# A change to a kernel

A Trainium2 kernel in raw Bass. Each change is traced through the code before it is run; then its result is given, and at the end why.

## The inputs

From the reference program:

~~~python
kernel_name = 'mk_xattn_seq_d4_seqx_r2_4c1af9'
~~~

The reference program's inputs, by name, type and shape:

~~~text
x: float32 [8, 512, 512]
ctx_2048: float32 [8, 512, 1024]
mask_S_fk1: float32 [512]
mask_S_fk0: float32 [512]
L0_xattn_Wq: float32 [512, 1024]
L0_xattn_Wk: float32 [1024, 1024]
L0_xattn_Wv: float32 [1024, 1024]
L0_xattn_Wo: float32 [1024, 512]
L0_xattn_bo: float32 [512]
L0_xattn_token_indices_A: int32 [2]
L0_xattn_token_indices_B: int32 [2]
L1_xattn_wq: float32 [512, 512]
L1_xattn_wk: float32 [1024, 128]
L1_xattn_wv: float32 [1024, 128]
L1_xattn_wo: float32 [512, 512]
L1_xattn_norm_w: float32 [512]
L2_xattn_wq: float32 [512, 512]
L2_xattn_wk: float32 [1024, 128]
L2_xattn_wv: float32 [1024, 128]
L2_xattn_wo: float32 [512, 512]
L2_xattn_norm_w: float32 [512]
L3_xattn_wq: float32 [512, 512]
L3_xattn_wk: float32 [1024, 128]
L3_xattn_wv: float32 [1024, 128]
L3_xattn_wo: float32 [512, 512]
L3_xattn_norm_w: float32 [512]
~~~

## The kernel

This version passes the check below. Parts that the changes do not touch are left out, as marked.

~~~python
from contextlib import ExitStack, contextmanager
import concourse.bass as bass
from concourse import mybir
P = 128
W = 512
F32 = mybir.dt.float32
F32R = mybir.dt.float32r
I32 = mybir.dt.int32
ALU = mybir.AluOpType
ACT = mybir.ActivationFunctionType
AX = mybir.AxisListType
B = 8
C = 512
CT = 1024
S = 512
# ... lines 16 to 20 left out
KT = S // P
QT = S // P
CK = C // P
EPS = 1e-5
SUPPRESS = 20.0
DMA = 16
# ... lines 27 to 30 left out
def project_contexts(nc, ctx_t, wk, wv, k_scratch, v_scratch, first, bias, bias_rows):
# ... lines 32 to 37 left out
    PAIRS = B // 2
# ... lines 39 to 46 left out
    with ExitStack() as mem:
        def sb(n, shape, dt):
            return mem.enter_context(nc.sbuf_tensor(f"{name}_{n}", shape, dt))
        def sem(n):
            return mem.enter_context(nc.semaphore(f"{name}_{n}"))
        w_hi = sb("w_hi", [P, KC, PROJ], F32R)
        w_lo = sb("w_lo", [P, KC, PROJ], F32R)
        c_hi = [sb(f"c_hi{i}", [P, KC, S], F32R) for i in range(2)]
        c_lo = [sb(f"c_lo{i}", [P, KC, S], F32R) for i in range(2)]
        raw = [sb(f"raw{i}", [P, 2 * S], F32) for i in range(RAW)]
        out = [sb(f"out{i}", [P, 2, W], F32R) for i in range(2)]
        PER = S // P
# ... lines 59 to 69 left out
        ps = mem.enter_context(nc.psum_tensor(f"{name}_ps", [P, BANKS, W], F32))
        raw_in = [sem(f"raw_in{i}") for i in range(RAW)]
        w_rounded = sem("w_rounded")
        w_split = sem("w_split")
# ... lines 74 to 93 left out
        def start_place(kind, i):
            at = START.index((kind, i))
# ... lines 96 to 115 left out
        def weights_behind(bb, par, n, last):
            if isinstance(bb, int) and bb == 0 and par == 0 and 0 <= n < KB - EARLY:
                return EARLY + n
            return KB + n if last and par == 1 and n >= 0 else None
        block = mem.enter_context(nc.Block())
        @block.gpsimd
        def _(pool):
            for credit in (*k_stored, *v_stored):
                pool.sem_inc(credit, 1)
            pool.iota(key_i[:, :], pattern=[[1, PER]], base=0, channel_multiplier=PER).then_inc(key_made, 1)
        @block.sync
        def _(sp):
# ... lines 128 to 135 left out
            for at, (kind, i) in enumerate(START):
                if at >= RAW:
                    before, j = START[at - RAW]
                    sp.wait_ge(c_split if before == "c" else w_split, j + 1)
# ... lines 140 to 143 left out
            def load_c_behind(b, place, j):
                sp.wait_ge(w_split, EARLY)
                sp.wait_ge(c_split, place * NCH + j - 1)
                load_c(b, place, j)
            def keys(bb, last):
                for par in range(2):
                    b = bb * 2 + par
                    for n in range(KB):
# ... lines 152 to 155 left out
                        if n in CHUNK_AT:
                            load_c_behind(0 if last and par == 1 else b + 1, b + 1, CHUNK_AT[n])
                        w = weights_behind(bb, par, n, last)
                        if w is not None:
                            sp.wait_ge(w_split, w)
                            load_w(w)
            def values(bb, last):
                for par in range(2):
                    b = bb * 2 + par
                    for n in range(VB):
# ... lines 166 to 169 left out
                        if n in CHUNK_AT and not (last and par == 1):
                            load_c_behind(b + 1, B + b + 1, CHUNK_AT[n])
                        if last and par == 1 and n == 0:
# ... lines 173 to 176 left out
                        if last and (par, n) in FIRST_AT:
                            i = FIRST_AT[par, n]
                            slot, count = f_place(i)
                            sp.wait_ge(f_split if i else w_split, i if i else 2 * KB)
# ... lines 181 to 194 left out
        def _(act):
# ... lines 196 to 208 left out
            def keys(bb, last):
                for par in range(2):
                    b = bb * 2 + par
                    for n in range(KB):
# ... lines 213 to 216 left out
                        w = weights_behind(bb, par, n - 1, last)
# ... lines 218 to 221 left out
            def values(bb, last):
                for par in range(2):
                    b = bb * 2 + par
                    for n in range(VB):
# ... lines 226 to 229 left out
                        if n in CHUNK_AT and not (last and par == 1):
                            round_c(B + b + 1, 1 - par, CHUNK_AT[n])
                        if last and (par, n - 1) in FIRST_AT:
# ... lines 233 to 243 left out
        def _(dve):
            def rest_w(n):
                slot, count = w_place(n)
                dve.wait_ge(w_rounded, n + 1)
                dve.tensor_tensor(columns(w_lo, n % KB), raw[slot].rearrange("p (k n) -> p k n", k=KC),
                                  as_f32(columns(w_hi, n % KB)), ALU.subtract).then_inc(w_split, 1)
# ... lines 250 to 259 left out
            def keys(bb, last):
                for par in range(2):
                    b = bb * 2 + par
                    for n in range(KB):
# ... lines 264 to 267 left out
                        w = weights_behind(bb, par, n - 1, last)
# ... lines 269 to 272 left out
            def values(bb, last):
                for par in range(2):
                    b = bb * 2 + par
                    for n in range(VB):
                        if n in CHUNK_AT and not (last and par == 1):
                            rest_c(B + b + 1, 1 - par, CHUNK_AT[n])
                        if last and (par, n - 1) in FIRST_AT:
# ... lines 280 to 285 left out
            def make_bias():
# ... lines 287 to 300 left out
                then(dve.tensor_scalar(tok_w[:, :], tok[:, :], 0.0, float(S), ALU.is_lt, ALU.mult))
# ... lines 302 to 315 left out
        def _(pe):
# ... lines 317 to 319 left out
            def keys(bb, last):
                for par in range(2):
                    b = bb * 2 + par
                    for n in range(KB):
                        m = par * KB + n
                        behind(k_taken, b * KB + n, 2 if m < 2 else BANKS)
                        for k in range(KC):
                            if n == 0 and k % 2 == 0:
                                pe.wait_ge(c_split, b * NCH + k // 2 + 1)
                            if k == 0:
                                pe.wait_ge(w_split, n + 1)
# ... lines 331 to 334 left out
            def values(bb, last):
                for par in range(2):
                    b = bb * 2 + par
                    for n in range(VB):
                        w, t, c0 = width(n), n % KT, n // KT * W
                        if isinstance(b, int) and b == 0 and n < BANKS:
                            pe.wait_ge(k_taken, B * KB - BANKS + n + 1)
                        else:
                            behind(v_taken, b * VB + n, BANKS)
                        if t == 0:
                            pe.wait_ge(w_split, KB + (c0 + w) // P)
                        for k in range(KC):
                            if n == 0 and k % 2 == 0:
                                pe.wait_ge(c_split, (B + b) * NCH + k // 2 + 1)
# ... lines 349 to 355 left out
class Kind:
    def __init__(self, layers, inner, head, shared_kv):
        self.layers = layers
        self.d = head
        self.T = inner // P
        self.H = P // head
        self.shared = shared_kv
        self.PASS = 4 * head // P
        self.NS = self.H // 2 * KT
        self.M = self.H * QT
        self.KHEADS = 1 if shared_kv else self.H
        assert self.M == 2 * self.NS and self.T % RING == 0
RING = 4
AHEAD = 3
def attention_layers(nc, name, kind, x_in, x_out, k_scratch, v_scratch, wq, wo, shared, norm_w=None,
                     bias=None):
    L, d, T, H, NS, M, PASS = kind.layers, kind.d, kind.T, kind.H, kind.NS, kind.M, kind.PASS
    N = L * B
    has_norm = norm_w is not None
    scale = d ** -0.5
# ... lines 376 to 382 stand in the diff
    PLACES = (10, 10, M, M, 12) if has_norm else (M,) * T + (0,)
    FIRST = [sum(PLACES[:t]) for t in range(T + 1)]
    PERIOD = T * M
    assert sum(PLACES) == PERIOD
    XT = CK if has_norm else CK // 2
    XC = CK // XT
# ... lines 389 to 395 stand in the diff
    with ExitStack() as mem:
        def sb(n, shape, dt):
            return mem.enter_context(nc.sbuf_tensor(f"{name}_{n}", shape, dt))
        def sem(n):
            return mem.enter_context(nc.semaphore(f"{name}_{n}"))
        wq_hi, wq_lo = (w[:, :, 0:T * P] for w in shared["wq"])
# ... lines 402 to 408 stand in the diff
        a_hi = sb("a_hi", [P, T, S], F32R)
        a_lo = sb("a_lo", [P, T, S], F32R)
        q_ops = sb("q_ops", [P, RING, H, PASS, S], F32R)
        k_ops = sb("k_ops", [P, RING, kind.KHEADS, PASS, S], F32R)
        v = sb("v", [P, KT, P], F32)
        probs = sb("probs", [P, NS, 2, S], F32)
        sums = sb("sums", [P, H // 2, 2, S], F32)
        stage = sb("stage", [P, 2, S], F32)
        results = sb("results", [P, RES, S], F32) if has_norm else stage
        max_cols = sb("max_cols", [P, 2, P + QT], F32)
        ident = sb("ident", [P, P], F32)
        ones = sb("ones", [P, P if has_norm else d], F32)
        if has_norm:
            w_raw = sb("w_raw", [P, 1, 4 * W], F32)
            qf = sb("qf", [P, S], F32)
            inv = sb("inv", [P, S], F32)
            sq = sb("sq", [P, CK, S], F32)
# ... lines 426 to 432 stand in the diff
        TURNB, QB = 2, 5
        if has_norm:
            MAXB = (4, 7, 5, 4, 7, 5, 4, 7, 4, 7) + (3 * (4, 7, 5) + (4,)) + (5 * (7, 4, 5) + (7,)) \
                + (5 * (4, 7, 5) + (4,)) + 4 * (7, 4, 5)
        else:
            MAXB = T * (4, 7, 5, 4, 7, 5, 4, 7)
        TAKEN_AT = {FIRST[t] + MAXB[FIRST[t]:].index(QB): t for t in range(T + 1) if PLACES[t]}
        SUMB = OUTB
        OB = (0, 1, 3, 2)
# ... lines 442 to 445 left out
        w_in = [sem(f"w_in{i}") for i in range(2)]
        nw_in = sem("nw_in")
        w_rounded = sem("w_rounded")
        w_split = sem("w_split")
        x_in_s = sem("x_in")
        x_hi_done = sem("x_hi_done")
        x_split = sem("x_split")
        sq_step = sem("sq_step")
        ssum_done = sem("ssum_done")
        ms_step = sem("ms_step")
# ... lines 456 to 480 left out
        stored = [sem(f"stored{i}") for i in range(RES)]
        def bank(i):
            return ps[:, i, :]
        def q_bank(t, early):
            return bank((QB, TURNB, OUTB)[t] if early else QB)
# ... lines 486 to 491 left out
        def max_place(it, p):
            u, n = divmod(LEAD + p, M)
            return it + u // T, u % T, n
        def k_head(h):
            return 0 if kind.shared else h
# ... lines 497 to 500 left out
        WCH = 2 * T * P * CK // (4 * W)
        HALF = WCH // 2
        def chunk(w, c):
            src = w.rearrange("(k p) n -> p k n", p=P)
            n = src.shape[1] // HALF
            return src[:, (c % HALF) * n:(c % HALF + 1) * n, :]
        def raw_chunk(c, slot):
            n = (CK if c < HALF else T) // HALF
            return w_raw[:, slot, :].rearrange("p (k n) -> p k n", k=n), range((c % HALF) * n, (c % HALF + 1) * n)
        block = mem.enter_context(nc.Block())
        X0 = P - d
        @block.sync
        def _(sp):
            def load_k(it, t, n=None):
                s = t % RING
                b, l = (0, 0) if n is None else (n % B, n // B)
                for i, part in enumerate((0, 1, 0)):
                    at = (i * d) % P
                    dst = as_f32(k_ops[at:at + d, s, :, (i * d) // P, :])
                    if kind.shared:
                        src = k_scratch[b, INNER0 // P + l, part][t * d:(t + 1) * d, :]
                        src = src.rearrange("(h p) s -> p h s", h=1)
                    else:
                        src = k_scratch[b, t, part].rearrange("(h p) s -> p h s", h=H)
                    sp.dma_start(dst, src).then_inc(k_in[s], DMA)
            def load_q(it, t):
                s = t % RING
                sp.wait_ge(q_lo, it * T + t + 1)
                for h in range(H):
                    for i, part in enumerate((qn_lo, qn_hi, qn_hi)):
                        at = (i * d) % P
                        sp.dma_start(as_f32(q_ops[at:at + d, s, h, (i * d) // P, :]),
                                     as_f32(part[h * d:(h + 1) * d, :])).then_inc(q_in[s], DMA)
            def load_v(t, n=None):
                b, l = (0, 0) if n is None else (n % B, n // B)
                src = v_scratch[b].rearrange("k p n -> p k n")
                if kind.shared:
                    sp.dma_start(v[:, :, :], src[:, :, bass.ds(INNER0 + l * KV, KV)]).then_inc(v_in, DMA)
                else:
                    sp.dma_start(v[:, :, :], src[:, :, t * P:(t + 1) * P]).then_inc(v_in, DMA)
            def load_x(b):
# ... lines 542 to 556 stand in the diff
                q_rows = as_f32(q_ops[:, :, :, PASS - 1, :]).rearrange("p s h n -> p (s h) n")
                k_rows = as_f32(k_ops[:, :, :, PASS - 1, :]).rearrange("p s h n -> p (s h) n")
                sp.wait_ge(consts_v, 3)
                sp.dma_start(q_rows[BIAS:BIAS + 4], spread(0, 4)).then_inc(rows_set, DMA)
                sp.wait_ge(consts, 3)
# ... lines 562 to 581 stand in the diff
                    sp.wait_ge(scored, 1 + (it * T + t) * NS)
# ... lines 583 to 592 stand in the diff
                            sp.dma_start(w_raw[:, 0, :].rearrange("p (k n) -> p k n", k=CK),
                                         chunk(wq[nxt // B], 0)).then_inc(w_in[0], DMA)
                            sp.dma_start(nw[:, :], norm_w[nxt // B]).then_inc(nw_in, DMA)
                    if t == LOAD_AT and has_norm:
                        with sp.If(it % B == B - 1):
                            sp.wait_ge(w_split, 2 * (it // B) + 3)
                            sp.dma_start(w_raw[:, 0, :].rearrange("p (k n) -> p k n", k=T),
                                         chunk(wo[nxt // B], 1)).then_inc(w_in[0], DMA)
                    if t == T - 1:
                        src = x_in[it % B]
                        sp.wait_ge(added, CK + it * CK)
                        for o in range(RS):
                            sp.dma_start(x_res[:, o, :], src[o * P:(o + 1) * P, :]).then_inc(res_in[o], DMA)
                    if not kind.shared:
                        sp.wait_ge(pv, 1 + (it * T + t + 1) * KT)
                        load_v((t + 1) % T, it if t + 1 < T else nxt)
                    if t < T - 1:
                        load_q(it_q, t_q)
                if kind.shared:
                    sp.wait_ge(pv, 1 + (it + 1) * (T * KT))
                    load_v(0, nxt)
                load_q(it + 1, AHEAD - 1)
                for o in range(CK):
                    sp.wait_ge(added, CK + it * CK + o + 1)
                    sp.dma_start(x_out[it % B][o * P:(o + 1) * P, :], results[:, o % RES, :])\
                        .then_inc(stored[o % RES], DMA)
                    if o + RS < CK:
                        sp.dma_start(x_res[:, (o + RS) % RS, :],
                                     x_in[it % B][(o + RS) * P:(o + RS + 1) * P, :])\
                            .then_inc(res_in[(o + RS) % RS], DMA)
            for i in range(RES):
                sp.wait_ge(stored[i], 1 + N * UR * DMA)
            sp.wait_ge(x_in_s, (N + 1 + EARLIER) * DMA)
            if has_norm:
                sp.wait_ge(w_in[0], (2 * L + 2) * DMA)
                sp.wait_ge(nw_in, (L + 1) * DMA)
            for t in range(AHEAD):
                sp.wait_ge(k_in[t], ring_count(N, t) * (3 * DMA))
                sp.wait_ge(q_in[t], ring_count(N, t) * (3 * H * DMA))
            sp.wait_ge(v_in, (N + 1 if kind.shared else N * T + 1) * DMA)
        @block.gpsimd
        def _(pool):
# ... lines 635 to 644 stand in the diff
                               pattern=[[-1, P]], channel_multiplier=1).then_inc(consts, 1)
            if not has_norm:
                pool.wait_ge(consts, 2)
                pool.memset(as_f32(k_ops[X0:SHIFT, :, :, PASS - 1, :]), 0.0).then_inc(consts, 1)
                pool.wait_ge(consts, 3)
                pool.memset(as_f32(k_ops[SHIFT:P, :, :, PASS - 1, :]), 1.0).then_inc(consts, 1)
            def sum_squares(n):
                for k in range(1, CK):
                    pool.wait_ge(sq_step, n * SQ + k)
                    pool.tensor_tensor(sq[:, 0, :], sq[:, 0, :], sq[:, k, :], ALU.add).then_inc(sq_step, 1)
            def sum_probs(it, t):
                for i in range(1, max(PRE)):
                    for hp in (hp for hp in range(H // 2) if i < PRE[hp]):
                        n = i * (H // 2) + hp
                        if i > 1:
                            pool.wait_ge(summed, (it * T + t) * SUMS + n - H + 1)
                        pool.wait_ge(exped, (it * T + t) * NS + n + 1)
                        pool.tensor_tensor(sums[:, hp], (probs if i == 1 else sums)[:, hp], probs[:, n], ALU.add)\
                            .then_inc(summed, 1)
            def rest_q(it, t):
                if has_norm:
                    pool.wait_ge(q_hi, it * T + t + 1)
                    pool.tensor_tensor(qn_lo[:, :], qf[:, :], as_f32(qn_hi[:, :]), ALU.subtract).then_inc(q_lo, 1)
            def rest_output(it, t):
# ... lines 669 to 676 stand in the diff
                sum_squares(1)
            with pool.Fori(0, N) as it:
                for t in range(T):
                    sum_probs(it, t)
                    if t > 0:
                        rest_output(it, t - 1)
                    rest_q(*place(it, t + AHEAD))
                    if t == T - 1:
                        rest_output(it, t)
                    if has_norm and t == T - 1:
                        sum_squares(it + 2)
        @block.scalar
        def _(act):
            def round_chunk(c, slot, count, l=0):
                act.wait_ge(w_in[slot], count * DMA)
                raw, ks = raw_chunk(c, slot)
                if c < HALF and has_norm:
                    act.wait_ge(nw_in, (l + 1) * DMA)
                for i, k in enumerate(ks):
                    if c < HALF and has_norm:
                        ins = act.activation(wq_hi[:, k, :], raw[:, i, :], ACT.Copy, scale=nw[:, k:k + 1])
                    else:
                        ins = act.activation((wq_hi if c < HALF else wo_hi)[:, k, :], raw[:, i, :], ACT.Copy)
                ins.then_inc(w_rounded, 1)
            def round_x(n, c):
                act.wait_ge(x_in_s, (n + 1) * DMA)
                act.activation(x_hi[:, c * XT:(c + 1) * XT, :], x_raw[:, c * XT:(c + 1) * XT, :], ACT.Copy).then_inc(x_hi_done, 1)
            def squares(n):
                act.wait_ge(x_in_s, (n + 1) * DMA)
                act.activation(sq[:, :, :], x_raw[:, :, :], ACT.Square).then_inc(sq_step, 1)
            def inv_rms(n):
                act.wait_ge(ms_step, MS * (n + 1))
# ... lines 709 to 725 left out
                                         ps[32 * h:32 * h + 1, TURNB, :], ACT.Copy)
                ins.then_inc(shifted, 1)
            def take_denominators(it, t):
                act.wait_ge(den_done, it * T + t + 1)
                if not has_norm and t < 2:
                    act.wait_ge(stored[t], 1 + it * (2 * DMA))
                if t >= 2:
                    act.wait_ge(o_lo, it * T + t - 1)
                act.activation(stage[:, t % 2, :], bank(DENB), ACT.Copy).then_inc(den_taken, 1)
            def round_output(it, t):
# ... lines 736 to 751 stand in the diff
            with act.Fori(0, N) as it:
                for t in range(T):
                    for s in range(NS):
                        act.wait_ge(scored, 1 + (it * T + t) * NS + s + 1)
                        act.activation(probs[:, s], ps[:, 2 * (s % 2):2 * (s % 2) + 2, :], ACT.Exp)\
                            .then_inc(exped, 1)
                        if t == SPLIT_AT and s in ((3,) if has_norm else (0, 2)):
                            round_x(it + 1, 0 if has_norm else s // 2)
                        if has_norm and t == T - 1 and s == NS - 1:
                            squares(it + 2)
                        if has_norm and t == 1 and s == NS - 1:
                            act.wait_ge(q_taken, (it + 1) * T)
                            inv_rms(it + 1)
                        if has_norm and t > 0 and s == 1:
# ... lines 766 to 771 stand in the diff
                        if has_norm and t == SPLIT_AT and s == NS // 2:
                            with act.If(it % B == B - 1):
                                round_chunk(0, 0, 2 * (it // B) + 3, it // B + 1)
                    if has_norm:
                        take_denominators(it, t)
                    shift(*place(it, t + 1))
                    if not has_norm:
                        take_denominators(it, t)
                        round_q(*place(it, t + AHEAD))
                    if has_norm and t == T - 1:
                        round_q(*place(it, t + AHEAD))
# ... lines 783 to 785 left out
        def _(dve):
            dve.memset(max_cols[:, :, :], 0.0).then_inc(consts_v, 1)
            dve.memset(ones[:, :], 1.0).then_inc(consts_v, 1)
# ... lines 789 to 791 left out
            def rest_chunk(c, slot, count):
                dve.wait_ge(w_rounded, count)
                raw, ks = raw_chunk(c, slot)
                hi, lo = (wq_hi, wq_lo) if c < HALF else (wo_hi, wo_lo)
                for i, k in enumerate(ks):
                    if c < HALF and has_norm:
                        ins = dve.scalar_tensor_tensor(out=lo[:, k, :], in0=raw[:, i, :], scalar=nw[:, k:k + 1],
                                                       in1=as_f32(hi[:, k, :]), op0=ALU.mult, op1=ALU.subtract)
                    else:
                        ins = dve.tensor_tensor(lo[:, k, :], raw[:, i, :], as_f32(hi[:, k, :]), ALU.subtract)
                ins.then_inc(w_split, 1)
            def mean_square(n):
                dve.wait_ge(ssum_done, n + 1)
                dve.tensor_scalar(ms[:, 0, :], bank(SUMB), 1.0 / C, EPS, ALU.mult, ALU.add).then_inc(ms_step, 1)
            def invert_mean_square(n, i):
                w = S // PARTS
                if i == 0:
                    dve.wait_ge(ms_step, MS * n + 1)
                dve.reciprocal(ms[:, 1, i * w:(i + 1) * w], ms[:, 0, i * w:(i + 1) * w]).then_inc(ms_step, 1)
# ... lines 811 to 821 left out
            def reduce_max(it, p):
# ... lines 823 to 825 left out
                dve.tensor_reduce(max_cols[:, t % 2, col:col + 1], bank(max_bank(p)),
                                  AX.X, ALU.max, negate=True).then_inc(reduced, 1)
            def split_x(n, c):
                dve.wait_ge(x_hi_done, n * XC + c + 1)
                dve.tensor_tensor(x_lo[:, c * XT:(c + 1) * XT, :], x_raw[:, c * XT:(c + 1) * XT, :],
                                  as_f32(x_hi[:, c * XT:(c + 1) * XT, :]), ALU.subtract).then_inc(x_split, 1)
            def reciprocals(it, t, parts):
                n = S // PARTS
                for i in parts:
                    if i == 0:
                        dve.wait_ge(den_taken, 1 + it * T + t + 1)
                    den = stage[:, t % 2, :]
                    dve.reciprocal(stage[:, t % 2, i * n:(i + 1) * n], den[:, i * n:(i + 1) * n])\
                        .then_inc(recip_done, 1)
            def normalise(it, t):
# ... lines 841 to 847 stand in the diff
                    invert_mean_square(0, i)
# ... lines 849 to 856 stand in the diff
                dve.wait_ge(res_in[o % RS], (it * (CK // RS) + o // RS + 1) * DMA)
                dve.wait_ge(stored[o % RES], 1 + it * (UR * DMA) + o // RES * DMA)
                if has_norm:
                    ins = dve.tensor_tensor(results[:, o % RES, :], bank(OB[o]), x_res[:, o % RS, :], ALU.add)
                else:
                    ins = dve.scalar_tensor_tensor(out=results[:, o % RES, :], in0=bank(OB[o]),
                                                   scalar=bo_cols[:, o:o + 1], in1=x_res[:, o % RS, :],
                                                   op0=ALU.add, op1=ALU.add)
                ins.then_inc(added, 1)
            def grouped_tile(it, t):
                p, main = FIRST[t], (8, 10, M, M)[t]
                for i in range(main):
# ... lines 869 to 873 left out
                    if t == 0 and i == 4:
                        with dve.If(it % B == 0):
                            rest_chunk(1, 0, 2 * (it // B) + 2)
                    if t == SPLIT_AT and i == 6:
                        with dve.If(it % B == B - 1):
                            rest_chunk(0, 0, 2 * (it // B) + 3)
                    if t == SPLIT_AT and i == main - 1:
                        split_x(it + 1, 0)
                reciprocals(it, t, range(2))
                if t == 0:
                    reduce_max(it, p + main)
                reciprocals(it, t, range(2, 3))
                if t == 0:
                    reduce_max(it, p + main + 1)
                take_q(*place(it, t + AHEAD))
                reciprocals(it, t, range(3, PARTS))
            def head_tile(it, t):
                p = FIRST[t]
                for i in range(M - 2):
# ... lines 893 to 900 stand in the diff
                reduce_max(it, p + M - 1)
                reciprocals(it, t, range(3, PARTS))
                take_q(*place(it, t + AHEAD))
            for p in range(-LEAD, 0):
                reduce_max(0, p)
            with dve.Fori(0, N) as it:
                if has_norm:
                    mean_square(it + 1)
                for t in range(T):
                    if has_norm:
# ... lines 911 to 919 left out
                    add_result(it, 1)
                    for i in range(6, 9):
                        reduce_max(it, FIRST[T] + i)
                    add_result(it, 2)
                    for i in range(9, 12):
                        reduce_max(it, FIRST[T] + i)
                    add_result(it, 3)
                else:
                    for o in range(CK):
                        add_result(it, o)
# ... lines 930 to 941 stand in the diff
                    if t == 0 and k % XT == 0:
                        pe.wait_ge(x_split, it * XC + k // XT + 1)
                    for i, (w, x) in enumerate(((wq_hi, x_hi), (wq_hi, x_lo), (wq_lo, x_hi))):
                        last = pe.matmul(q_bank(t, early), w[:, k, t * P:(t + 1) * P], x[:, k, :],
                                         start=(k == 0 and i == 0), stop=(k == CK - 1 and i == 2))
                if CK - 1 in tiles:
                    last.then_inc(q_proj, 1)
            def maxima(it, p):
                it_m, t, n = max_place(it, p)
# ... lines 951 to 954 left out
                if p in TAKEN_AT:
                    pe.wait_ge(bank_q, it * T + TAKEN_AT[p] + AHEAD)
                if last_use(max_bank(p), p) >= -LEAD:
                    pe.wait_ge(reduced, max_count(it, last_use(max_bank(p), p)))
                pe.matmul(bank(max_bank(p)), q_ops[0:SHIFT, s, h, PASS - 1, q * P:(q + 1) * P],
                          k_ops[0:SHIFT, s, k_head(h), PASS - 1, :], start=True, stop=True).then_inc(smax, 1)
            def turn(it, t):
                pe.wait_ge(reduced, (it * T + t + 1) * M)
                for q in range(QT):
                    last = pe.transpose(ps[:, TURNB, q * P:(q + 1) * P], max_cols[:, t % 2, q:q + P], ident[:, :])
                last.then_inc(turned, 1)
            def scores(it, t, n):
# ... lines 967 to 969 left out
                if n < 2 and t == 0:
                    pe.wait_ge(added, CK + it * CK - 2 + 2 * n)
                if n == 1:
                    pe.wait_ge(den_taken, 1 + it * T + t)
                if n >= 2:
                    pe.wait_ge(exped, (it * T + t) * NS + n - 1)
                for j in range(2):
                    h = 2 * hp + j
                    for p in range(PASS):
                        last = pe.matmul(bank(2 * (n % 2) + j), k_ops[:, s, k_head(h), p, kt * P:(kt + 1) * P],
                                         q_ops[:, s, h, p, :], start=(p == 0), stop=(p == PASS - 1))
                last.then_inc(scored, 1)
            def outputs(it, t, kt):
                if kt == 0:
                    if kind.shared:
# ... lines 985 to 989 left out
                pe.wait_ge(exped, (it * T + t) * NS + (kt + 1) * (H // 2))
                for h in range(H):
                    c0 = (t if kind.shared else h) * d
                    last = pe.matmul(ps[h * d:(h + 1) * d, OUTB, :], v[:, kt, c0:c0 + d],
                                     probs[:, kt * (H // 2) + h // 2, h % 2, :],
                                     start=(kt == 0), stop=(kt == KT - 1), skip_group_check=True)
                last.then_inc(pv, 1)
            def denominators(it, t):
                late = range(PRE[0], KT)
                for kt in late:
                    for h in range(H):
                        pe.matmul(ps[h * d:(h + 1) * d, DENB, :], ones[:, 0:d],
                                  probs[:, kt * (H // 2) + h // 2, h % 2, :], start=(kt == late[0]), stop=False,
                                  skip_group_check=True)
                pe.wait_ge(summed, (it * T + t + 1) * SUMS)
                for h in range(H):
                    last = pe.matmul(ps[h * d:(h + 1) * d, DENB, :], ones[:, 0:d], sums[:, h // 2, h % 2, :],
                                     start=(len(late) == 0), stop=True, skip_group_check=True)
                last.then_inc(den_done, 1)
            def project_out(it, o, tiles):
                if OB[o] == TURNB and 0 in tiles:
                    pe.wait_ge(shifted, (it + 1) * T + 1)
                for t in tiles:
                    for i, (w, a) in enumerate(((wo_hi, a_hi), (wo_hi, a_lo), (wo_lo, a_hi))):
                        last = pe.matmul(bank(OB[o]), w[:, t, o * P:(o + 1) * P], a[:, t, :],
                                         start=(t == 0 and i == 0), stop=(t == T - 1 and i == 2))
                if T - 1 in tiles:
                    last.then_inc(o_proj, 1)
# ... lines 1018 to 1026 stand in the diff
                pe.wait_ge(consts_v, 3)
                pe.wait_ge(rows_set, 3 * DMA)
            pe.wait_ge(bank_q, AHEAD)
            for p in range(-LEAD, 0):
                maxima(0, p)
                if p == M - 1 - LEAD:
                    turn(0, 0)
            def free_q(it, t):
                p = FIRST[t + 1] - (2 if not has_norm or t == 0 else 0)
                pe.wait_ge(reduced, max_count(it, last_use(QB, p)))
            def light_tile(it, t):
# ... lines 1038 to 1040 left out
                if t == 0:
                    sum_squares(it + 1)
# ... lines 1043 to 1045 left out
                if t == 0:
                    pe.wait_ge(ms_step, MS * (it + 1) + 1)
# ... lines 1048 to 1060 left out
                denominators(it, t)
                turn(*place(it, t + 1))
                free_q(it, t)
                project_q(*place(it, t + AHEAD), tiles=range(2))
                if t == 0:
                    maxima(it, p + 2 * half)
                project_q(*place(it, t + AHEAD), tiles=range(2, CK))
                if t == 0:
                    maxima(it, p + 2 * half + 1)
            def full_tile(it, t):
# ... lines 1071 to 1099 left out
                denominators(it, t)
                turn(*place(it, t + 1))
                free_q(it, t)
                project_q(*place(it, t + AHEAD))
            def head_tile(it, t):
                p = FIRST[t]
                for n in range(NS):
                    scores(it, t, n)
                    maxima(it, p + n)
                for i in range(NS, M - 2):
                    maxima(it, p + i)
# ... lines 1111 to 1119 stand in the diff
            with pe.Fori(0, N) as it:
                if has_norm:
                    light_tile(it, 0)
                    light_tile(it, 1)
                    full_tile(it, 2)
                    full_tile(it, 3)
                    p = FIRST[T]
                    pe.wait_ge(w_split, WCH * (it // B + 1))
                    pe.wait_ge(o_lo, (it + 1) * T - 1)
                    project_out(it, 0, [0])
# ... lines 1130 to 1143 left out
                    for o in range(2, CK):
# ... lines 1145 to 1151 left out
                else:
                    for t in range(T):
                        head_tile(it, t)
                    pe.wait_ge(w_split, HALF)
# ... lines 1156 to 1161 left out
                    for o in range(2, CK):
                        project_out(it, o, range(T))
def build(nc, a, out):
    k_scratch = nc.dram_tensor("k_scratch", (B, PROJ // P, 2, P, S), F32, kind="Internal").ap()
    bias_rows = nc.dram_tensor("bias_rows", (6, S), F32, kind="Internal").ap()
    v_scratch = nc.dram_tensor("v_scratch", (B, KT, P, PROJ), F32, kind="Internal").ap()
    bias = dict(bo=a["bo"], rows=bias_rows, mask_a=a["mask_a"], mask_b=a["mask_b"], tok_a=a["tok_a"], tok_b=a["tok_b"])
    with ExitStack() as mem:
        def halves(n, shape):
            return [mem.enter_context(nc.sbuf_tensor(f"{n}_{part}", shape, F32R)) for part in ("hi", "lo")]
        shared = dict(wq=halves("wq", [P, CK, INNER0]), x=halves("x", [P, CK, S]))
        x_rows = a["x_t"][0].rearrange("(k p) s -> p k s", p=P)
        wq_rows = a["wq0"][0].rearrange("(k p) n -> p k n", p=P)
# ... lines 1175 to 1180 stand in the diff
                         a["wq"], a["wo"], shared, norm_w=a["norm_w"])
def kernel(**inputs):
    import numpy as np
    import concourse.bacc as bacc
    from concourse.bass_utils import run_bass_kernel_spmd
    own = range(1, LAYERS + 1)
    arrays = {
        "x_t": inputs["x"].transpose(0, 2, 1),
        "ctx_t": inputs["ctx_2048"].transpose(0, 2, 1),
        "wk": np.concatenate([inputs["L0_xattn_Wk"]] + [inputs[f"L{i}_xattn_wk"] for i in own], axis=1),
# ... lines 1191 to 1194 left out
        "wo": np.stack([inputs[f"L{i}_xattn_wo"] for i in own]),
        "norm_w": np.stack([inputs[f"L{i}_xattn_norm_w"].reshape(CK, P).T for i in own]),
        "bo": inputs["L0_xattn_bo"].reshape(CK, P).T,
# ... lines 1198 to 1206 left out
    out = nc.dram_tensor("out_t", (B, C, S), F32, kind="ExternalOutput").ap()
# ... lines 1208 to 1210 left out
~~~

## The check

Each version is built for the chip and then run in the instruction-level simulator with its race detector on. The run must end, and the outputs must be finite and agree with the reference within bounds. A version can fail by a data race, a semaphore race, a deadlock, NaN or inf, wrong values, a read of memory that it has not written, or a refusal by the build. The simulator fills memory that was never written with NaN and refuses most reads of bytes that still belong to an earlier tile. The race detector takes semaphore waits and drains, with what follows from them, as order. Queue order serves between TensorE's matmuls and transposes, except in the row-tile case below; on another engine it does not order a compute instruction's write after an earlier compute instruction's read, whatever the distance. It also counts as data races, when nothing orders them, two engines on one PSUM bank and 32-partition quadrant, reads included; two matmuls from different row tiles of one tiling mode into one bank and quadrant; and two Pool instructions in which different Q7 cores both read or both write the same 16 partitions, the cores being counted from each operand's start partition. A wait on an engine's compute instruction covers its earlier compute instructions. Most reads of SBUF or PSUM bytes last written under another tensor's name are refused, padding included.

## Change 1, to the kernel above

~~~diff
--- before.py
+++ after.py
@@ -376,7 +376,7 @@
     UT = T // RING
     PRE = (KT - 1, KT - 1) if has_norm else (KT,)
     SUMS = sum(PRE) - len(PRE)
-    XAT = (1, 4)
+    WO_AT = (1, 3)
     PARTS = 4
     SPLIT_AT = T - AHEAD
     LEAD = M + (12 if has_norm else 2)
@@ -389,7 +389,7 @@
     SQ = CK
     MS = 1 + PARTS
     EARLIER = 1 if has_norm else 0
-    LOAD_AT = 2 if has_norm else 0
+    LOAD_AT = 2 if has_norm else T - 4
     RS = 4 if kind.shared else 1
     RES = 4 if kind.shared else 2
     UR = CK // RES
@@ -402,7 +402,7 @@
         wo_hi = sb("wo_hi", [P, T, C], F32R)
         wo_lo = sb("wo_lo", [P, T, C], F32R)
         x_hi, x_lo = shared["x"]
-        x_raw = sb("x_raw", [P, CK, S], F32)
+        x_raw = shared["x_raw"]
         x_res = sb("x_res", [P, RS, S], F32)
         qn_hi = sb("qn_hi", [P, S], F32R)
         qn_lo = sb("qn_lo", [P, S], F32R)
@@ -426,7 +426,7 @@
             ms = sb("ms", [P, 2, S], F32)
             nw = sb("nw", [P, CK], F32)
         else:
-            w_raw = probs[:, 0:4].rearrange("p (a b) c s -> p a (b c s)", a=2)
+            w_raw = x_raw[:, :, :].rearrange("p (a k) s -> p a (k s)", a=1)
             bo_cols = sb("bo_cols", [P, C // P], F32)
         ps = mem.enter_context(nc.psum_tensor(f"{name}_ps", [P, 8, W], F32))
         OUTB, DENB = 6, 3
@@ -542,15 +542,11 @@
                 src = x_in[b].rearrange("(k p) s -> p k s", p=P)
                 sp.dma_start(x_raw[:, :, :], src).then_inc(x_in_s, DMA)
             if has_norm:
-                load_x(0)
                 sp.dma_start(nw[:, :], norm_w[0]).then_inc(nw_in, DMA)
                 sp.dma_start(w_raw[:, 0, :].rearrange("p (k n) -> p k n", k=CK), chunk(wq[0], 0)).then_inc(w_in[0], DMA)
             else:
                 sp.dma_start(bo_cols[:, :], bias["bo"]).then_inc(rows_in, DMA)
                 load_k(0, 0)
-                load_v(0)
-                for c in range(HALF):
-                    sp.dma_start(raw_chunk(HALF + c, c)[0], chunk(wo[0], HALF + c)).then_inc(w_in[c], DMA)
                 def spread(row, n):
                     rows = bias["rows"][row:row + n]
                     return rows.rearrange("r (a s) -> r a s", a=1).broadcast_to((n, RING * H, S))
@@ -562,20 +558,20 @@
                 for i in range(2):
                     sp.dma_start(k_rows[BIAS + 2 * i:BIAS + 2 * i + 2], spread(4, 2)).then_inc(rows_set, DMA)
                 load_q(0, 0)
-                for t in range(1, AHEAD):
-                    load_k(0, t)
+                load_k(0, 1)
+                load_q(0, 1)
+                load_v(0)
+                load_k(0, 2)
+                load_q(0, 2)
+                sp.dma_start(raw_chunk(HALF, 0)[0], chunk(wo[0], HALF)).then_inc(w_in[0], DMA)
             if has_norm:
-                for t in range(AHEAD):
-                    load_k(0, t)
-                load_v(0)
-                sp.wait_ge(x_split, 1)
-                sp.wait_ge(sq_step, 1)
+                sp.wait_ge(sq_step, SQ)
                 load_x(1)
                 sp.wait_ge(w_split, 1)
                 sp.dma_start(w_raw[:, 0, :].rearrange("p (k n) -> p k n", k=T), chunk(wo[0], 1))\
                     .then_inc(w_in[0], DMA)
-            for t in range(0 if has_norm else 1, AHEAD):
-                load_q(0, t)
+                for t in range(AHEAD):
+                    load_q(0, t)
             with sp.Fori(0, N) as it:
                 nxt = (it + 1) % N
                 for t in range(T):
@@ -583,10 +579,26 @@
                     it_q, t_q = place(it, t + AHEAD)
                     load_k(it_q, t_q, it if t + AHEAD < T else nxt)
                     if t == LOAD_AT:
-                        sp.wait_ge(x_split, (it + 1 + EARLIER) * XC)
-                        for i in range(RES):
-                            sp.wait_ge(stored[i], 1 + it * (UR * DMA))
-                        load_x((it + 1 + EARLIER) % B)
+                        def x_free():
+                            sp.wait_ge(x_split, (it + 1 + EARLIER) * XC)
+                            for i in range(RES):
+                                sp.wait_ge(stored[i], 1 + it * (UR * DMA))
+                        if has_norm:
+                            x_free()
+                            load_x((it + 2) % B)
+                        else:
+                            with sp.If(it < N - 1):
+                                sp.wait_ge(w_split, HALF)
+                                x_free()
+                                load_x((it + 1) % B)
+                            with sp.Else():
+                                x_free()
+                                sp.dma_start(x_raw[:, :, :], x_out[0].rearrange("(k p) s -> p k s", p=P))\
+                                    .then_inc(x_in_s, DMA)
+                    if t == WO_AT[1] - 1 and not has_norm:
+                        with sp.If(it == 0):
+                            sp.wait_ge(w_split, 1)
+                            sp.dma_start(raw_chunk(HALF + 1, 0)[0], chunk(wo[0], HALF + 1)).then_inc(w_in[0], DMA)
                     if t == 0 and has_norm:
                         with sp.If(it % B == B - 1):
                             sp.wait_ge(w_split, 2 * (it // B) + 2)
@@ -635,10 +647,11 @@
             for credit in (scored, pv, normed, den_taken, *stored):
                 pool.sem_inc(credit, 1)
             pool.sem_inc(added, CK)
-            if not has_norm:
-                pool.sem_inc(x_in_s, DMA)
-                pool.sem_inc(x_hi_done, XC)
-                pool.sem_inc(x_split, XC)
+            pool.sem_inc(x_in_s, DMA)
+            pool.sem_inc(x_hi_done, XC)
+            pool.sem_inc(x_split, XC)
+            if has_norm:
+                pool.sem_inc(sq_step, CK - 1)
             pool.memset(ident[:, :], 0.0).then_inc(consts, 1)
             pool.wait_ge(consts, 1)
             pool.affine_select(out=ident[:, :], in_=ident[:, :], compare_op=ALU.not_equal, fill=1.0, base=0,
@@ -669,8 +682,6 @@
                 pool.wait_ge(o_hi, it * T + t + 1)
                 pool.tensor_tensor(a_lo[:, t, :], stage[:, t % 2, :], as_f32(a_hi[:, t, :]), ALU.subtract)\
                     .then_inc(o_lo, 1)
-            if has_norm:
-                sum_squares(0)
             for t in range(AHEAD):
                 rest_q(0, t)
             if has_norm:
@@ -736,16 +747,11 @@
                 act.wait_ge(normed, 1 + it * T + t + 1)
                 act.activation(a_hi[:, t, :], stage[:, t % 2, :], ACT.Copy).then_inc(o_hi, 1)
             if has_norm:
-                round_x(0, 0)
                 squares(0)
                 round_chunk(0, 0, 1)
                 inv_rms(0)
             for t in range(AHEAD):
                 round_q(0, t, first=(t == 0), early=True)
-            if not has_norm:
-                for c in range(HALF):
-                    round_chunk(HALF + c, c, 1)
-                act.wait_ge(w_split, HALF)
             shift(0, 0)
             if has_norm:
                 squares(1)
@@ -766,6 +772,9 @@
                             round_q(*place(it, t - 1 + AHEAD))
                         if t > 0 and s == NS // 2:
                             round_output(it, t - 1)
+                        if not has_norm and t in WO_AT and s == NS // 2:
+                            with act.If(it == 0):
+                                round_chunk(HALF + WO_AT.index(t), 0, WO_AT.index(t) + 1)
                         if has_norm and t == 0 and s == NS // 2:
                             with act.If(it % B == 0):
                                 round_chunk(1, 0, 2 * (it // B) + 2)
@@ -841,7 +850,6 @@
                 dve.wait_ge(recip_done, (it * T + t + 1) * PARTS)
                 dve.tensor_tensor(stage[:, t % 2, :], bank(OUTB), stage[:, t % 2, :], ALU.mult).then_inc(normed, 1)
             if has_norm:
-                split_x(0, 0)
                 rest_chunk(0, 0, 1)
                 mean_square(0)
                 for i in range(PARTS):
@@ -849,8 +857,6 @@
             for t in range(AHEAD):
                 take_q(0, t, first=(t == 0), early=True)
             if not has_norm:
-                for c in range(HALF):
-                    rest_chunk(HALF + c, c, c + 1)
                 dve.wait_ge(rows_in, DMA)
             def add_result(it, o):
                 dve.wait_ge(o_proj, it * CK + o + 1)
@@ -893,8 +899,12 @@
                     reduce_max(it, p + i)
                     if t > 0 and i == 0:
                         normalise(it, t - 1)
-                    if t == SPLIT_AT and i in XAT:
-                        split_x(it + 1, XAT.index(i))
+                    if t in WO_AT and i == M // 2:
+                        with dve.If(it == 0):
+                            rest_chunk(HALF + WO_AT.index(t), 0, WO_AT.index(t) + 1)
+                if t == SPLIT_AT:
+                    for c in range(XC):
+                        split_x(it + 1, c)
                 reciprocals(it, t, range(2))
                 reduce_max(it, p + M - 2)
                 reciprocals(it, t, range(2, 3))
@@ -930,12 +940,13 @@
         @block.tensor
         def _(pe):
             bank_q = q_taken if has_norm else q_lo
-            def sum_squares(n):
+            def sum_squares(n, parts=1):
                 pe.wait_ge(sq_step, (n + 1) * SQ)
-                pe.matmul(bank(SUMB), ones[:, :], sq[:, 0, :], start=True, stop=True).then_inc(ssum_done, 1)
+                for k in range(parts):
+                    last = pe.matmul(bank(SUMB), ones[:, :], sq[:, k, :], start=(k == 0), stop=(k == parts - 1))
+                last.then_inc(ssum_done, 1)
             def project_q(it, t, tiles=range(CK), first=False, early=False):
                 if t == 0 and 0 in tiles and has_norm:
-                    pe.wait_ge(ms_step, MS * it + 1)
                     if not first:
                         pe.wait_ge(w_split, 2 * (it // B) + 1)
                 for k in tiles:
@@ -1018,9 +1029,11 @@
             if has_norm:
                 pe.wait_ge(consts, 2)
                 pe.wait_ge(consts_v, 4)
-                sum_squares(0)
+                sum_squares(0, CK)
                 pe.wait_ge(w_split, 1)
             for t in range(AHEAD):
+                if has_norm and t == AHEAD - 1:
+                    pe.wait_ge(ms_step, 1)
                 project_q(0, t, first=(t == 0), early=True)
             if not has_norm:
                 pe.wait_ge(consts, 4)
@@ -1111,9 +1124,9 @@
                 for kt in range(KT):
                     outputs(it, t, kt)
                 turn(*place(it, t + 1))
-                denominators(it, t)
                 free_q(it, t)
                 project_q(*place(it, t + AHEAD), tiles=range(2))
+                denominators(it, t)
                 maxima(it, p + M - 2)
                 project_q(*place(it, t + AHEAD), tiles=range(2, CK))
                 maxima(it, p + M - 1)
@@ -1175,6 +1188,7 @@
         first = [(x_rows[:, 2 * i:2 * i + 2, :], *(x[:, 2 * i:2 * i + 2, :] for x in shared["x"])) for i in range(2)]
         first += [(wq_rows[:, k:k + 1, :], *(w[:, k:k + 1, :] for w in shared["wq"])) for k in range(CK)]
         project_contexts(nc, a["ctx_t"], a["wk"], a["wv"], k_scratch, v_scratch, first, bias, bias["rows"])
+        shared["x_raw"] = mem.enter_context(nc.sbuf_tensor("x_raw", [P, CK, S], F32))
         attention_layers(nc, "a0", Kind(1, INNER0, 64, False), a["x_t"], out, k_scratch, v_scratch,
                          a["wq0"], a["wo0"], shared, bias=bias)
         attention_layers(nc, "a1", Kind(LAYERS, INNER, 32, True), out, out, k_scratch, v_scratch,
~~~

### Trace

1. The diff, hunk by hunk.
   - `XAT` goes, and `WO_AT = (1, 3)` arrives.
   - `LOAD_AT` for a0 becomes `T - 4`.
   - `x_raw` becomes `shared["x_raw"]`. In a0, `w_raw` becomes a view of it with one slot.
   - Sync prologue: both layers lose or move their `load_x`, `load_k`, `load_v` and `load_q` calls. a0 loads a single wo chunk.
   - Sync loop: a0 loads x under `sp.If(it < N - 1)`, otherwise `x_out[0]`. The second wo chunk loads at t=2 of it=0.
   - Pool: credits on `x_in_s`, `x_hi_done` and `x_split` in both layers, plus `sq_step` +3 in a1. `sum_squares(0)` goes.
   - Scalar: `round_x(0,0)` goes, and the wo rounding moves into the loop.
   - Vector: `split_x(0,0)` goes, `rest_chunk` moves into the loop, and `split_x` moves behind the maxima.
   - Tensor: `sum_squares(0, CK)` accumulates over parts, the `ms_step` wait moves, and `denominators` comes after the first two projection tiles.
   - `build` allocates `x_raw` after the context projection.

2. Sizes. The old a0 code used two slots with one chunk each, so HALF=2. WCH = 2·T·128·4/2048 = T/2 = 4, which gives T=8. With d=64: H=2, NS=4, M=8, SPLIT_AT=5, LOAD_AT=4, XC=2. a1 has d=32, so H=4, NS=8, M=16. Its four `PLACES` before the tail give T=4, hence HALF=1, SPLIT_AT=1 and XC=1.

3. a0, wo chunks in `x_raw`. Is the new view legal? `x_raw` is [P,4,512] and becomes [P,1,2048]; a chunk is 4 rows of 512, so the shapes match. Chunk 2 raises `w_in[0]` to 16, ACT rounds it at t=1, s=2, and DVE takes the rest at t=1, i=4, so `w_split`=1. SP at t=2 waits for 1 and loads chunk 3 (`w_in[0]`=32). ACT and DVE handle that at t=3 with count 2. SP then waits `w_split` >= 2 before `load_x(1)` at t=4. The overwrites are ordered.

4. Does SP's wait at t=2 stall a0? DVE at t=1, i=4 reduces p=12, which looks ahead 10 places to 22, in tile 2. K and Q of tiles 0 to 2 are loaded in a0's prologue: `load_k(0, 0)`, `load_k(0, 1)`, `load_k(0, 2)` and three `load_q`. No cycle forms here.

5. a0, last trip (it=7). `x_free` waits `stored[i]` >= 1 + 7·32 = 225, which is every store of trips 0 to 6. `x_out[0]` was stored in trip 0, so the read is ordered; the Trainium skill's DMA page says the full increment means the data has landed. `x_in_s` reaches 16 + 7·16 + 16 = 144 = (N+1)·16, matching the final wait. `round_x(8, c)` and `split_x(8, c)` fill the shared halves with the x that a1 begins with.

6. a1, start of the squares. The credit is 3 and `squares(0)` adds 1, so `sq_step`=4. PE waits (0+1)·4 and adds four slabs of `sq`. SP waits `SQ`=4 before `load_x(1)`, so ACT has read `x_raw`. `squares(1)` comes after `inv_rms(0)`, which depends on `ssum_done` through DVE, so PE has finished with `sq`. Its increment makes 5, which is Pool's first wait in `sum_squares(1)`. This closes.

7. The moved `ms_step` wait: early projection tile 2 uses `OUTB`=6, which is also `SUMB`. The wait for `ms_step` >= 1 stands exactly before it. Tiles 0 and 1 use banks 5 and 2. Closed.

8. a0's `head_tile` order. `free_q` waits for the last use of bank 5, which is place 5 of 8 in the tile; DVE reaches it before `reciprocals`, which needs the denominators. The projection of tiles 0 and 1 does not depend on the denominators, so no cycle arises. `split_x` at SPLIT_AT stands before `reciprocals` and needs only ACT's `round_x`, done at s=0 and s=2.

9. a1's sync prologue, written out after the change:
   - the first `if has_norm` arm: `nw` DMA, then `w_raw` DMA;
   - the second: `sp.wait_ge(sq_step, SQ)`, `load_x(1)`, `sp.wait_ge(w_split, 1)`, the wo DMA, then `load_q(0, t)` for three tiles.

   Where do K and V of tile 0 come from? The deleted lines are `for t in range(AHEAD): load_k(0, t)` and `load_v(0)`. The replacements `load_k(0, 0)`, `load_k(0, 1)`, `load_k(0, 2)` and `load_v(0)` all stand in the `else` arm, which only a0 takes. The hunk counts (15 to 11 lines, 20 to 20) leave no hidden line, and the printed text between the hunks belongs to the bias rows.

10. Does something else load them? `k_ops`, `v`, and by the same naming `k_in` and `v_in`, are per layer, so a0's loads do not serve. The loop at it=0, t=0 calls `load_k(*place(0, 3), ...)`, which is tile 3 in slot 3. Slot 0 next gets K at t=1, after SP waits `scored` >= 1 + 8. Those scores need slot 0's K for tile 0. PE's exact `k_in` wait is among left-out lines, so this cycle is very likely but not printed in full.

11. `v_in` can be counted from printed lines. For shared KV the only load left is `load_v(0, nxt)`, once per trip, N in all. SP ends with `sp.wait_ge(v_in, (N + 1 if kind.shared else ...) * DMA)`, that is (N+1)·16. The count stops at N·16, so that wait can never be met. Pool's credit list is `scored, pv, normed, den_taken, *stored`, with nothing for `v_in`. Even if PE had no wait on K or V, SP would never get past that wait.

12. Weighing. The a0 changes and the `x_raw` handover hold in the printed lines. In a1 the prologue loads of K for tiles 0 to 2 and of V are gone. PE most likely stops at its first maxima or scores, SP then stops on `scored` or `q_lo`, and the final `v_in` wait is unreachable on every schedule. An unwritten read of `k_ops` would come first only if the hidden PE wait on `k_in` did not exist, and the semaphore serves no other evident purpose. The forecast is a hang in a1.

Verdict before the run: it deadlocks (chance of passing: 3 in 100).

### Result

The version deadlocked.

~~~text
DeadlockException: Deadlock detected!
simulate(): machine quiescent with 25 timeline(s) still parked — deadlock:
  core 0 I-8599: parked on SemWait { wait: SyncWait { sync_type: semaphore, id: 190, ant_name: Some("a1_q_lo"), wait_mode: sem_ge_reg, wait_value: None, wait_reg: Some("SP_tmp_8595") }, receive_overhead_ns: 0 }
  core 0 I-8854: parked on SemWait { wait: SyncWait { sync_type: semaphore, id: 183, ant_name: Some("a1_sq_step"), wait_mode: sem_ge_imm, wait_value: Some(5), wait_reg: None }, receive_overhead_ns: 35 }
  core 0 I-9043: parked on SemWait { wait: SyncWait { sync_type: semaphore, id: 202, ant_name: Some("a1_turned"), wait_mode: sem_ge_imm, wait_value: Some(1), wait_reg: None }, receive_overhead_ns: 8 }
  core 0 I-9356: parked on SemWait { wait: SyncWait { sync_type: semaphore, id: 200, ant_name: Some("a1_smax"), wait_mode: sem_ge_imm, wait_value: Some(1), wait_reg: None }, receive_overhead_ns: 7 }
[cut]
~~~

## Trying a fix

Steps 9 to 11 found it. DVE waits for `a1_smax` 1, ACT's `shift(0, 0)` for `a1_turned` 1, Pool for `a1_sq_step` 5 from the later `squares(1)`, and SP for `a1_q_lo`. PE's stop is cut, likely on `k_in`. The prologue must regain its K and V loads.

~~~diff
--- before.py
+++ after.py
@@ -566,4 +566,7 @@
                 sp.dma_start(raw_chunk(HALF, 0)[0], chunk(wo[0], HALF)).then_inc(w_in[0], DMA)
             if has_norm:
+                for t in range(AHEAD):
+                    load_k(0, t)
+                load_v(0)
                 sp.wait_ge(sq_step, SQ)
                 load_x(1)
~~~

The loads fill slots 0 to 2 and `v` ahead of any wait, as the earlier kernel did, so PE's maxima can start and `v_in` reaches N + 1 loads. They write no byte that the moved x loads use and take no new space. The remaining risk is a fault in a1's loop, which the hang kept from running, or in the x handover's values; the printed counts close, so passing is likely. Chance of passing: 88 in 100.

The patched version passed the check.

The pass confirms that the restored K and V loads end the hang; the patched version was not run on a chip. The patch cures the fault by issuing the missing transfers, and it keeps everything else the change set out to do. It gives up only the deletion of these lines for `a1`. PE's `k_in` wait stays a likely reading of left-out lines.

## Why change 1 failed

Every count that a layer waits for needs an instruction or a credit in that same layer to supply it. Each call of `attention_layers` has its own `k_in`, `v_in`, `k_ops` and `v`. Before the change, the `has_norm` arm issued the K loads and `load_v(0)` itself, which protected `a1`.

The code settles the chip too: `v_in` can never reach (N + 1) * 16, so a run there would hang (not run).

The trace in hindsight. The forecast was right. Step 9 decided it, by finding the deleted loads and their replacements in the other arm. Step 11 made the hang certain from printed lines alone, through `v_in`. Step 10 rested on PE's left-out `k_in` wait and said so; the message fits such a wait, since even the first `smax` increment is missing. Step 12 offered `scored` or `q_lo` for SP, and the message names `q_lo`. Step 1 counted `load_x` among the prologue calls that both layers lose or move; before the change only `a1`'s prologue made that call. Step 6 named `squares(1)` as what makes 5 and left out that `shift(0, 0)` stands before it, which is how Pool stops at 4. The patched version shows that the `a0` changes and the `x_raw` handover pass the simulator together with the restored loads.

To carry over. When a change moves prologue loads between the arms of a flag in code that serves two layers, write out each layer's prologue separately and count every load semaphore's increments against its final wait.
